# A change to a kernel

A Trainium2 kernel in Tile. Each change is traced through the code before it is run; then its result is given, and at the end why.

## The inputs

From the reference program:

~~~python
kernel_name = 'mk_macaron_d1_jaxref_r8_e16eb8'
_drawn_inputs = setup_inputs
def setup_inputs(seed: int=0):
    np.random.seed(seed)
    _w = jnp.asarray
    def _L0_attn_setup():
        import jax, jax.numpy as jnp
        import numpy as np
        B, S, E, H, G = (2, 256, 256, 16, 4)
        D = E // H
        key = jax.random.key(seed)
        ks = jax.random.split(key, 7)
        scale = 1.0 / np.sqrt(E)
        x = jax.random.normal(ks[0], (B, S, E), dtype=jnp.float32)
        Wq = jax.random.normal(ks[1], (H, E, D), dtype=jnp.float32) * scale
        bq = jax.random.normal(ks[2], (H, D), dtype=jnp.float32) * 0.02
        Wk = jax.random.normal(ks[3], (G, E, D), dtype=jnp.float32) * scale
        bk = jax.random.normal(ks[4], (G, D), dtype=jnp.float32) * 0.02
        Wv = jax.random.normal(ks[5], (G, E, D), dtype=jnp.float32) * scale
        bv = jax.random.normal(ks[6], (G, D), dtype=jnp.float32) * 0.02
        return {'x': x, 'Wq': Wq, 'bq': bq, 'Wk': Wk, 'bk': bk, 'Wv': Wv, 'bv': bv}
    _L0_attn_in = _L0_attn_setup()
    def _L0_ffn_setup():
        import jax, jax.numpy as jnp
        import numpy as np
        D_MODEL = 256
        D_EXPERT = 1024
        EPS = 1e-08
        def ternary_quant(w):
            scale = jnp.mean(jnp.abs(w)) + EPS
            q = jnp.clip(jnp.round(w / scale), -1.0, 1.0) * scale
            return w + jax.lax.stop_gradient(q - w)
        key = jax.random.key(seed)
        k_x, k_up, k_gate, k_down = jax.random.split(key, 4)
        std_in = 1.0 / np.sqrt(D_MODEL)
        std_exp = 1.0 / np.sqrt(D_EXPERT)
        return {'x': jax.random.normal(k_x, (4, 256, D_MODEL), dtype=jnp.float32), 'W_up': jax.random.normal(k_up, (D_EXPERT, D_MODEL), dtype=jnp.float32) * std_in, 'W_gate': jax.random.normal(k_gate, (D_EXPERT, D_MODEL), dtype=jnp.float32) * std_in, 'W_down': jax.random.normal(k_down, (D_MODEL, D_EXPERT), dtype=jnp.float32) * std_exp}
    _L0_ffn_in = _L0_ffn_setup()
    _d = {'L0_attn_x': _L0_attn_in['x'], 'L0_attn_Wq': _L0_attn_in['Wq'], 'L0_attn_bq': _L0_attn_in['bq'], 'L0_attn_Wk': _L0_attn_in['Wk'], 'L0_attn_bk': _L0_attn_in['bk'], 'L0_attn_Wv': _L0_attn_in['Wv'], 'L0_attn_bv': _L0_attn_in['bv'], 'L0_ffn_W_up': _L0_ffn_in['W_up'], 'L0_ffn_W_gate': _L0_ffn_in['W_gate'], 'L0_ffn_W_down': _L0_ffn_in['W_down']}
    _x0 = _d['L0_attn_x']
    _d['L0_attn_x'] = jax.random.normal(jax.random.fold_in(jax.random.key(seed), 1), (16, 256, 256), dtype=_x0.dtype)
    del _x0
    return _d
def setup_inputs(seed=0):
    import zlib
    import numpy as np
    out = dict(_drawn_inputs(seed))
    spreads = {}
    factors = {'L0_attn_bq': 8.0, 'L0_attn_bk': 8.0}
    for name, (base, spread) in spreads.items():
        noise = np.random.default_rng([zlib.crc32(name.encode()), seed]).standard_normal(out[name].shape)
        drawn = base * np.exp(spread * noise) if base else spread * noise
        out[name] = jnp.asarray(drawn.astype(out[name].dtype))
    for name, factor in factors.items():
        out[name] = (out[name] * factor).astype(out[name].dtype)
    return out
~~~

## The kernel

This version passes the check below.

~~~python
from contextlib import ExitStack
import concourse.bass as bass
import concourse.tile as tile
from concourse import mybir
from concourse.masks import make_identity
from concourse._compat import with_exitstack
F32 = mybir.dt.float32
F16 = mybir.dt.float16
BF16 = mybir.dt.bfloat16
I32 = mybir.dt.int32
AF = mybir.ActivationFunctionType
ALU = mybir.AluOpType
AX = mybir.AxisListType
PSUM = bass.MemoryType.PSUM
DRAM = bass.MemoryType.DRAM
P = 128
LN_EPS = 1e-5
TERNARY_EPS = 1e-8
MASK = 61440.0
QTOP = 2.0**12
MROW = 2.0**15
WTOP = 2.0**14
AHEAD = 6
SILU = 4
LAG_NORM = 7.0
DOWN_AT = 3
DOWN_GAP = 2
LAG_DOWN = 3.0
NACT = 2
NCUT = 4
PINF1 = 1
TDA = 0
PINA = 0
PINM = 1
NWARM = 17
NWARM2 = 3
NACT0 = 2
EARLY_F = 3
EARLY_A = 2
LAG_LOAD0 = 12.0
LAG_ROWS0 = 5.0
HP_PARTS = 1000
HP_CAUSAL = 0
HP_NORM = 0
HP_FFN = 0
TD = 2
TDS = 1
DS = 1
C_QUERIES = 14
C_SPLIT = 13
C_TOP = 9
C_MOST = 5
LAG_NORM0 = 10.0
DOWN_AT0 = 5
DOWN_GAP0 = 1
QKV_LEAD = 11
LAG_ANORM = 6.0
LAG_LOAD = 12.0
GAP_PEAK = 1.0
PEAKS = 2
LAG_PARTS = 1.5
LAG_ROWS = 4.0
G1 = 1
G2 = 1
G3 = 1
GAP_EXP = 1.0
LAG_MAX = 5.0
LAG_PROB = 3.0
PACE = 1.2
PACE_START = 10.0
NORM = 1024.0
HALF = NORM / 2
@with_exitstack
def macaron_kernel(
    ctx: ExitStack,
    tc: tile.TileContext,
    x: bass.AP,
    w_upT: bass.AP,
    w_gateT: bass.AP,
    w_downT: bass.AP,
    w_qkv: bass.AP,
    b_qkv: bass.AP,
    out: bass.AP,
):
    nc = tc.nc
    B, S, E = x.shape
    F = w_upT.shape[1]
    G, D = 4, 16
    H = E // D
    EC, FC = E // P, F // P
    TT = 512 // P
    NSB = B * S // 512
    NP = 4
    KP = NP * D
    KR = KP + 32
    U = S // 4
    PLAIN, EVEN, ODD = range(3)
    scale = 1.0 / D**0.5
    assert S == 2 * P and H * D == E
    box = {"in_order": False}
    class Engine:
        def __init__(self, engine):
            self.engine = engine
        def __getattr__(self, name):
            fn = getattr(self.engine, name)
            if not callable(fn):
                return fn
            def issue(*args, **kwargs):
                ins = fn(*args, **kwargs)
                if box["in_order"]:
                    tc.keep_in_program_order(ins)
                return ins
            return issue
    vector, scalar, gpsimd, tensor = (Engine(e) for e in (nc.vector, nc.scalar, nc.gpsimd, nc.tensor))
    x_t = x.rearrange("(n s) (t p) e -> n p (s t) e", s=2, t=2)
    out_t = out.rearrange("(n s) (t p) e -> n p (s t) e", s=2, t=2)
    const = ctx.enter_context(tc.tile_pool(name="const", bufs=1))
    small = ctx.enter_context(tc.tile_pool(name="small", bufs=4))
    psum = ctx.enter_context(tc.tile_pool(name="psum", bufs=8, space=PSUM))
    def bank(shape, name, dtype=F32):
        t = psum.tile([P, 2048 // mybir.dt.size(dtype)], dtype, tag="ps", name=name)
        n = 1
        for d in shape[1:]:
            n *= d
        v = t[: shape[0], :n]
        if len(shape) == 3:
            v = v.rearrange("p (a b) -> p a b", a=shape[1])
        elif len(shape) == 4:
            v = v.rearrange("p (a b c) -> p a b c", a=shape[1], b=shape[2])
        return v
    xs = [const.tile([P, TT, E], F32, tag=f"x{n}", name=f"x{n}") for n in range(NSB)]
    tu = const.tile([P, EC, F], F16, tag="tu", name="tu")
    tg = const.tile([P, EC, F], F16, tag="tg", name="tg")
    td = const.tile([P, FC, E], F16, tag="td", name="td")
    bqkv = const.tile([P, 3], F32, tag="bqkv", name="bqkv")
    wparts = const.tile([P, 2, EC, 3 * P], F16, tag="wparts", name="wparts")
    unscale = const.tile([P, 3], F32, tag="unscale", name="unscale")
    exp_scale = const.tile([P, 1], F32, tag="exp_scale", name="exp_scale")
    fp = ctx.enter_context(tc.tile_pool(name="fp", bufs=3))
    ap_ = ctx.enter_context(tc.tile_pool(name="ap", bufs=2))
    NBUF = 3
    NVAL = 3
    raw = [const.tile([P, H * S // 2], F32, tag=f"Qs{i}", name=f"Qs{i}") for i in range(NBUF)]
    wu = raw[0].rearrange("p (c f) -> p c f", c=EC)
    wg = raw[1].rearrange("p (c f) -> p c f", c=EC)
    wd = raw[2].rearrange("p (c e) -> p c e", c=FC)
    QS = [r.bitcast(F16).rearrange("p (t h q) -> p t h q", t=2, h=H) for r in raw]
    wqkv = ap_.tile([P, 3, 512], F32, tag="pT", name="wqkv", bufs=3)[:, :EC, : 3 * P]
    def load_x(n):
        nc.sync.dma_start(xs[n], x_t[n])
    for s in range(2):
        nc.sync.dma_start(xs[0][:, 2 * s : 2 * s + 2], x_t[0][:, 2 * s : 2 * s + 2])
    for w, w_t in ((wu, w_upT), (wg, w_gateT)):
        for i in range(NCUT):
            cut = slice(i * F // NCUT, (i + 1) * F // NCUT)
            nc.sync.dma_start(w[:, :, cut], w_t.rearrange("(c p) f -> p c f", p=P)[:, :, cut])
    load_x(1)
    nc.sync.dma_start(wd, w_downT.rearrange("(c p) e -> p c e", p=P))
    def load_rest():
        nc.sync.dma_start(wqkv, w_qkv.rearrange("(c p) f -> p c f", p=P))
        nc.sync.dma_start(bqkv, b_qkv)
        for n in range(2, NSB):
            load_x(n)
    ident = const.tile([P, P], F32, tag="ident", name="ident")
    make_identity(nc, ident)
    identh = const.tile([P, P], F16, tag="identh", name="identh")
    ones = const.tile([P, P], F32, tag="ones", name="ones")
    vector.memset(ones, 1.0)
    neg_half = const.tile([P, TT], F32, tag="neg_half", name="neg_half")
    vector.memset(neg_half, -0.5)
    def warm(n, name):
        if n:
            pw = bank([P, P], f"warm_{name}")
            for _ in range(n):
                tensor.matmul(pw, ones, ones, start=True, stop=True)
    def pin(yes, ins):
        if yes:
            tc.keep_in_program_order(ins)
    lnp = ctx.enter_context(tc.tile_pool(name="lnp", bufs=2))
    hp = ctx.enter_context(tc.tile_pool(name="hp", bufs=2))
    dram = ctx.enter_context(tc.tile_pool(name="dram", bufs=2, space=DRAM))
    Ks = [const.tile([KR + 3, G, 3, S], F16, tag=f"ks{i}", name=f"ks{i}") for i in range(NBUF)]
    VT = [const.tile([P, TT, G, 32], F32, tag=f"vt{i}", name=f"vt{i}") for i in range(NVAL)]
    def constant_rows():
        c = ap_.tile([P, 2, 1536], F16, tag="pT", name="constant_rows", bufs=3)
        k, v = c[:, 0, : 3 * S], c[:, 1, :P]
        gpsimd.memset(k[KP:KR], 0.0)
        ku = k[KP:KR].rearrange("p (v u k) -> p v u k", v=3, k=U)
        for which, base in ((EVEN, 0), (ODD, 32)):
            gpsimd.affine_select(
                out=ku[:, which], in_=ku[:, which], pattern=[[0, S // U], [-1, U]],
                compare_op=ALU.is_ge, fill=-MASK, base=base, channel_multiplier=1,
            )
        gpsimd.memset(k[KR : KR + 3], -MROW)
        gpsimd.memset(v[KP:KR], 0.0)
        vj = v[KP:KR].rearrange("p (j b) -> p j b", b=4)
        gpsimd.affine_select(
            out=vj, in_=vj, pattern=[[1, 32], [0, 4]], compare_op=ALU.not_equal,
            fill=MASK, base=0, channel_multiplier=-1,
        )
        box["keys"], box["queries"] = k, v
    def constant_keys():
        for to in Ks:
            nc.sync.dma_start(
                to[KP : KR + 3].rearrange("p g v k -> p g (v k)"),
                box["keys"][KP : KR + 3].unsqueeze(1).to_broadcast([KR + 3 - KP, G, 3 * S]),
            )
    def constant_values():
        for v in VT:
            gpsimd.memset(v, 0.0)
            gpsimd.memset(v[:, :, :, D : D + 1], 1.0)
    def constant_queries():
        for to in QS:
            nc.sync.dma_start(
                to[KP:KR].rearrange("p t h q -> p (t h) q"),
                box["queries"][KP:KR].unsqueeze(1).to_broadcast([32, 2 * H, P]),
            )
    def total(acc, part, first, last):
        tensor.matmul(acc, ones, part, start=first, stop=last)
    def affine(name, acc, factor, eps):
        to = const.tile([P, 1], F32, tag=name, name=name)
        vector.tensor_scalar(to, acc, factor / (E * F), eps, ALU.mult, ALU.add)
        return to
    def half_sign(engine, to, w):
        engine.tensor_scalar(to, w, 0.0, 0.5, ALU.is_ge, ALU.subtract)
    def ternary(t, size, cut, sign):
        vector.scalar_tensor_tensor(t, size, cut, sign, ALU.is_gt, ALU.mult)
    def norm_stages(n, name, factor, finish, early=False):
        xn = lnp.tile([P, TT, E], F32, tag="xn", name=f"xn_{name}", bufs=1)
        mv = small.tile([P, TT, nc.vector.BN_AGGR_DIM], F32, tag="mv", name=f"mv_{name}")
        rstd = small.tile([P, TT], F32, tag="rstd", name=f"rstd_{name}")
        def stats():
            st = small.tile([P, TT, nc.vector.BN_STATS_DIM], F32, tag="st", name=f"st_{name}")
            for t in range(TT):
                pin(PINA if name[0] == "a" else PINF1 if name in ("f0_1", "f0_2") else 0, vector.bn_stats(st[:, t, :], xs[n][:, t, :]))
            for t in range(TT):
                vector.bn_aggr(mv[:, t, :], st[:, t, :])
            ve = small.tile([P, TT], F32, tag="ve", name=f"ve_{name}")
            vector.tensor_scalar(
                ve, mv[:, :, 1], LN_EPS, 1.0 / (factor * factor), ALU.add, ALU.mult
            )
            gpsimd.tensor_tensor(rstd, ve, neg_half, ALU.pow)
        def normalize():
            on_scalar = NACT0 if early else NACT
            shift = small.tile([P, TT], F32, tag="shift", name=f"shift_{name}")
            vector.scalar_tensor_tensor(shift, mv[:, :, 0], -1.0, rstd, ALU.mult, ALU.mult)
            for t in range(TT):
                if t < on_scalar:
                    scalar.activation(
                        xn[:, t, :], xs[n][:, t, :], AF.Identity,
                        bias=shift[:, t : t + 1], scale=rstd[:, t : t + 1],
                    )
                else:
                    vector.tensor_scalar(
                        xn[:, t, :], xs[n][:, t, :], mv[:, t, 0:1], rstd[:, t : t + 1],
                        ALU.subtract, ALU.mult,
                    )
        return [stats, normalize] + [lambda f=f: f(xn) for f in finish]
    def ffn_norm(n, name, tag="xT", early=False):
        parts = lnp.tile([P, 2, EC, TT, P], F16, tag="xparts", name=f"xparts_{name}")
        xT = lnp.tile([P, 2 * EC * TT, P], F16, tag=tag, name=f"xT_{name}", bufs=2 if tag == "xT" else 1)
        def high(xn):
            scalar.copy(parts[:, 0].rearrange("p c t e -> p t c e"), xn.rearrange("p t (c e) -> p t c e", c=EC))
        def low(xn):
            gpsimd.tensor_tensor(
                parts[:, 1].rearrange("p c t e -> p t c e"),
                xn.rearrange("p t (c e) -> p t c e", c=EC),
                parts[:, 0].rearrange("p c t e -> p t c e"), ALU.subtract,
            )
            nc.sync.dma_start(xT, parts.rearrange("p a c t e -> p (a c t e)"), transpose=True)
        view = xT.rearrange("p (a c t) q -> p a c (t q)", a=2, c=EC)
        return view, norm_stages(n, name, NORM, [high, low], early)
    class EarlyNorm:
        def __init__(self, n, name):
            self.n, self.name = n, name
            xT = lnp.tile([P, 2 * EC * TT, P], F16, tag="xT", name=f"xT_{name}")
            self.view = xT.rearrange("p (a c t) q -> p a c (t q)", a=2, c=EC)
            self.xn = lnp.tile([P, TT, E], F32, tag="xn", name=f"xn_{name}", bufs=1)
            self.mv = small.tile([P, TT, nc.vector.BN_AGGR_DIM], F32, tag="mv", name=f"mv_{name}")
            self.rstd = small.tile([P, TT], F32, tag="rstd", name=f"rstd_{name}")
            self.st = small.tile([P, TT, nc.vector.BN_STATS_DIM], F32, tag="st", name=f"st_{name}")
            self.ve = small.tile([P, TT], F32, tag="ve", name=f"ve_{name}")
            self.banks = {}
        def stats(self, tokens):
            for t in tokens:
                vector.bn_stats(self.st[:, t, :], xs[self.n][:, t, :])
        def scales(self, lo, hi):
            for t in range(lo, hi):
                vector.bn_aggr(self.mv[:, t, :], self.st[:, t, :])
            vector.tensor_scalar(
                self.ve[:, lo:hi], self.mv[:, lo:hi, 1], LN_EPS, 1.0 / (NORM * NORM), ALU.add, ALU.mult
            )
            gpsimd.tensor_tensor(self.rstd[:, lo:hi], self.ve[:, lo:hi], neg_half[:, lo:hi], ALU.pow)
        def shift(self, lo, hi):
            self.by = small.tile([P, TT], F32, tag="shift", name=f"shift_{self.name}")
            vector.scalar_tensor_tensor(
                self.by[:, lo:hi], self.mv[:, lo:hi, 0], -1.0, self.rstd[:, lo:hi], ALU.mult, ALU.mult
            )
        def by_vector(self, t):
            vector.tensor_scalar(
                self.xn[:, t, :], xs[self.n][:, t, :], self.mv[:, t, 0:1], self.rstd[:, t : t + 1],
                ALU.subtract, ALU.mult,
            )
        def by_scalar(self, t):
            scalar.activation(
                self.xn[:, t, :], xs[self.n][:, t, :], AF.Identity,
                bias=self.by[:, t : t + 1], scale=self.rstd[:, t : t + 1],
            )
        def transpose(self, c, tokens):
            if c not in self.banks:
                self.banks[c] = bank([P, TT, P], f"xt_{self.name}_{c}")
            for t in tokens:
                tensor.transpose(self.banks[c][:, t, :], self.xn[:, t, c * P : (c + 1) * P], ident)
        def high(self, c):
            scalar.copy(self.view[:, 0, c, :], self.banks[c].rearrange("p t q -> p (t q)"))
        def low(self, c):
            vector.tensor_tensor(
                self.view[:, 1, c, :], self.banks[c].rearrange("p t q -> p (t q)"),
                self.view[:, 0, c, :], ALU.subtract,
            )
    waiting = []
    def later(k, fn):
        waiting.append([k, fn])
    def urgent(yes, fn):
        if not yes:
            return fn
        def wrapped(*args):
            with tc.high_priority(yes):
                fn(*args)
        return wrapped
    def tick():
        nonlocal waiting
        due = []
        keep = []
        for w in waiting:
            w[0] -= 1
            (due if w[0] <= 0 else keep).append(w)
        waiting = keep
        for w in due:
            w[1]()
    def stagger(stages, gaps=None):
        at = 0
        for i, s in enumerate(stages):
            if i == 0:
                s()
            else:
                at += gaps[i - 1] if gaps else 1
                later(at, s)
    scales = {}
    ffn_ready = {}
    def ffn_prepare(key):
        n, p = key
        view, stages = ffn_norm(n, f"f{p}_{n}", early=p == 0 and n < EARLY_F)
        ffn_ready[key] = view
        return stages
    hidden = {}
    def products(key, f, w, acc):
        for c in range(EC):
            for a in range(2):
                tensor.matmul(
                    acc, w[:, c, f * P : (f + 1) * P], ffn_ready[key][:, a, c, :],
                    start=(c == 0 and a == 0), stop=(c == EC - 1 and a == 1),
                )
    class Unit:
        def __init__(self, key, f):
            self.key, self.f = key, f
            self.name = f"{key[1]}_{key[0]}_{f}"
            if f == 0:
                hidden[key] = hp.tile([P, FC, 2, 512], F16, tag="hT", name=f"hT_{key[1]}_{key[0]}")
            self.hT = hidden[key]
        def up(self):
            self.u = bank([P, 512], f"u_{self.name}")
            products(self.key, self.f, tu, self.u)
        def gate(self):
            self.g = bank([P, 512], f"g_{self.name}")
            products(self.key, self.f, tg, self.g)
        def curve(self):
            self.th = fp.tile([P, 512], F32, tag="th", name=f"th_{self.name}")
            if self.key in order[:SILU]:
                scalar.activation(self.th, self.u, AF.Silu, scale=scales["one_u"])
            else:
                scalar.activation(self.th, self.u, AF.Tanh, scale=scales["half_u"])
        def join(self):
            self.h = fp.tile([P, 512], F32, tag="h", name=f"h_{self.name}")
            if self.key in order[:SILU]:
                vector.scalar_tensor_tensor(self.h, self.g, scales["per_u"], self.th, ALU.mult, ALU.mult)
            else:
                tmp = fp.tile([P, 512], F32, tag="tmp", name=f"tmp_{self.name}")
                vector.scalar_tensor_tensor(tmp, self.th, 1.0, self.u, ALU.add, ALU.mult)
                vector.scalar_tensor_tensor(
                    self.h, self.g, 0.25 / (HALF * HALF), tmp, ALU.mult, ALU.mult
                )
        def high(self):
            scalar.copy(self.hT[:, self.f, 0, :], self.h)
        def low(self):
            gpsimd.tensor_tensor(self.hT[:, self.f, 1, :], self.h, self.hT[:, self.f, 0, :], ALU.subtract)
    def ffn_unit(key, f):
        unit = Unit(key, f)
        unit.up()
        unit.gate()
        unit.curve()
        unit.join()
        def split():
            unit.high()
            unit.low()
        later(1, urgent(HP_FFN, split))
    def ffn_down(key, t):
        n, p = key
        hT = hidden[key]
        acc = bank([P, E], f"d_{p}_{n}_{t}")
        for f in range(FC):
            for a in range(2):
                tensor.matmul(
                    acc, hT[:, f, a, t * P : (t + 1) * P], td[:, f, :],
                    start=(f == 0 and a == 0), stop=(f == FC - 1 and a == 1),
                )
        xt = xs[n][:, t, :]
        vector.scalar_tensor_tensor(xt, acc, scales["out"], xt, ALU.mult, ALU.add)
        if p == 1:
            nc.sync.dma_start(out_t[n][:, t, :], xt)
    made = {}
    def attention_prepare(n):
        view, stages = ffn_norm(n, f"a_{n}", "xTa", n < EARLY_A)
        made[n] = {"xT": view}
        return stages
    def project(n, j):
        xT = made[n]["xT"]
        ps = bank([P, 512], f"qkv_{n}_{j}")
        terms = [(a, b, c) for a, b in ((0, 0), (0, 1), (1, 0)) for c in range(EC)]
        for i, (a, b, c) in enumerate(terms):
            tensor.matmul(
                ps, wparts[:, a, c, j * P : (j + 1) * P], xT[:, b, c, :],
                start=(i == 0), stop=(i == len(terms) - 1),
            )
        rows = P if j < 2 else G * D
        full = ap_.tile([P, 512], F32, tag="full", name=f"full_{n}_{j}")
        sp = ap_.tile([P, 2, 512], F16, tag="sp", name=f"sp_{n}_{j}")
        if j < 2:
            to = full.rearrange("p (t j b) -> p t j b", t=TT, b=4)
            src = ps.rearrange("p (t b j) -> p t j b", t=TT, b=4)
        else:
            to, src = full, ps
        scalar.activation(
            to, src, AF.Identity, bias=bqkv[:, j : j + 1], scale=unscale[:, j : j + 1]
        )
        if j == 2:
            made[n]["full"] = full
            dr = dram.tile([KP, G, 512], F16, tag="kd", name=f"kd_{n}")
            made[n]["kd"] = dr
        else:
            dr = dram.tile([KP, H // 2, 512], F16, tag=f"qd{j}", name=f"qd{j}_{n}")
            made[n][f"qd{j}"] = dr
        high = sp[:, 0].rearrange("p (t j b) -> p t j b", t=TT, b=4) if j < 2 else sp[:, 0]
        vector.tensor_scalar(
            high[:rows], src[:rows], unscale[:rows, j : j + 1], bqkv[:rows, j : j + 1], ALU.mult, ALU.add
        )
        def last():
            gpsimd.tensor_tensor(sp[:rows, 1, :], full[:rows], sp[:rows, 0, :], ALU.subtract)
            v = dr.rearrange("(r d) h t -> (d h) r t", r=NP)
            src = sp[:rows]
            if j < 2:
                nc.sync.dma_start(v[:, 0:2], src)
                nc.sync.dma_start(v[:, 2:4], src)
            else:
                for r in range(2):
                    nc.sync.dma_start(
                        v[:, 2 * r : 2 * r + 2], src[:, r : r + 1, :].to_broadcast([rows, 2, 512])
                    )
        later(1, last)
    def values(n):
        vT = made[n]["full"]
        pv = bank([P, TT, G, D], f"v_{n}")
        for t in range(TT):
            tensor.transpose(
                pv[:, t].rearrange("p g d -> p (g d)"),
                vT[G * D :, t * P : (t + 1) * P], ident[G * D :, G * D :],
            )
        vector.tensor_copy(VT[n % NVAL][:, :, :, 0:D], pv)
    def load(q):
        n, s = divmod(q, 2)
        Qs, k = QS[q % NBUF], Ks[q % NBUF][0:KP]
        made[n][s] = Qs
        for j in range(2):
            for t in range(2):
                nc.sync.dma_start(
                    Qs[0:KP, t, j * H // 2 : (j + 1) * H // 2, :],
                    made[n][f"qd{j}"][:, :, s * S + t * P : s * S + (t + 1) * P],
                )
        src = made[n]["kd"][:, :, s * S : (s + 1) * S]
        for which in range(3):
            nc.sync.dma_start(k[:, :, which, :], src)
    peaks = {}
    def peak(q, u):
        n, s = divmod(q, 2)
        Qs = made[n][s].rearrange("p t h (j b) -> p t (h j) b", b=4)
        if u == 0:
            peaks[q] = small.tile([P, 10, 8], F32, tag="tops", name=f"tops_{q}", bufs=2)
        sc = bank([P, 8, U], f"s_{q}_{u}")
        k = Ks[q % NBUF][0:KR]
        def scores(at, g, b):
            c, odd = divmod(b, 2)
            for which, first, n in ((PLAIN, 0, c), (ODD if odd else EVEN, c, 1)):
                if n:
                    tensor.matmul(
                        sc[:, at : at + n, :], Qs[0:KR, b // 4, g * P : (g + 1) * P, b % 4],
                        k[:, g, which, first * U : (first + n) * U], start=True, stop=True,
                    )
                at += n
        if u < 8:
            g, odd = divmod(u, 2)
            scores(0, g, 6 + odd)
            scores(4, g, 4 + odd)
            scores(7, g, odd)
        else:
            for i in range(4):
                scores(2 * i, 2 * (u - 8) + i // 2, 2 + i % 2)
        vector.tensor_reduce(peaks[q][:, u, :], sc, AX.X, ALU.max)
    def peak_parts(q):
        tops = peaks.pop(q)
        pm = bank([P, 2, G * 8], f"peak_{q}")
        pk = pm[:, 0].rearrange("p (t g b) -> p t g b", t=2, g=G)
        each = tops[:, 0:8, :].rearrange("p (g e) k -> p g e k", g=G)
        pairs = tops[:, 8:10, :].rearrange("p a (g e k) -> p (a g) e k", g=2, e=2)
        vector.tensor_reduce(pk[:, 1, :, 2:4], each[:, :, :, 0:4], AX.X, ALU.max)
        vector.tensor_reduce(pk[:, 1, :, 0:2], each[:, :, :, 4:7], AX.X, ALU.max)
        vector.tensor_reduce(pk[:, 0, :, 2:4], pairs, AX.X, ALU.max)
        vector.tensor_reduce(pk[:, 0, :, 0:2], each[:, :, :, 7:8], AX.X, ALU.max)
        r = pm[:, 1]
        parts4 = small.tile([P, 3, 2 * G, 4], F16, tag="pparts", name=f"pparts_{q}")
        parts = parts4.rearrange("p a c b -> p a (c b)")
        p2 = pm[:, 0]
        vector.tensor_scalar(parts[:, 0], p2, 1.0 / MROW, None, ALU.mult)
        vector.scalar_tensor_tensor(r, p2, 1.0 / MROW, parts[:, 0], ALU.mult, ALU.subtract)
        vector.tensor_copy(parts[:, 1], r)
        vector.tensor_tensor(parts[:, 2], r, parts[:, 1], ALU.subtract)
        peaks[q] = parts4
    def peak_rows(q):
        n, s = divmod(q, 2)
        parts = peaks.pop(q)
        pt = bank([6 * G, 4, P], f"pt_{q}", F16)
        for b in range(4):
            tensor.transpose(pt[:, b, :], parts[:, :, :, b].rearrange("p a c -> p (a c)"), identh)
        rows = small.tile([6 * G, 4 * P], F16, tag="prows", name=f"prows_{q}", bufs=1)
        scalar.copy(rows.rearrange("c (p b) -> c p b", b=4), pt.rearrange("c b p -> c p b"))
        scalar.dma_start(
            made[n][s][KR : KR + 3].rearrange("a t (g h) q -> a (t g) (h q)", g=G), rows
        )
    probs = {}
    def exponents(q, g):
        n, s = divmod(q, 2)
        Qs, ks = made[n][s], Ks[q % NBUF]
        pT = ap_.tile([P, 3, 512], F32, tag="pT", name=f"pT_{q}_{g}", bufs=3)
        probs[q, g] = pT
        every = slice(0, KR + 3)
        for u in range(3):
            sc = bank([P, 512], f"st_{q}_{g}_{u}")
            if u < 2:
                keys, mov = ks[every, g, PLAIN, 0:P], Qs[every, u, 4 * g : 4 * g + 4, :]
            else:
                keys, mov = ks[every, g, PLAIN, P:], Qs[every, 1, 4 * g : 4 * g + 4, :]
            tensor.matmul(sc, keys, mov, start=True, stop=True)
            scalar.activation(
                pT[:, u, :].rearrange("p (h b j) -> p h b j", h=4, b=4),
                sc.rearrange("p (h j b) -> p h b j", h=4, b=4), AF.Exp, scale=exp_scale,
            )
        def causal():
            for u in (0, 2):
                v = pT[:, u, :].rearrange("p (h t) -> p h t", h=4)
                gpsimd.affine_select(
                    out=v, in_=v, pattern=[[0, 4], [1, P]], compare_op=ALU.is_ge,
                    fill=0.0, base=0, channel_multiplier=-1,
                )
        later(1, urgent(HP_CAUSAL, causal))
    sums = {}
    def weighted(q, gp):
        n, s = divmod(q, 2)
        v = VT[n % NVAL]
        groups = (2 * gp, 2 * gp + 1)
        pT = [probs.pop((q, g)) for g in groups]
        o = [bank([P, S], f"o_{q}_{g}") for g in groups]
        first = True
        for half in range(2):
            for i2, g in enumerate(groups):
                for i in range(4):
                    at = o[i2][32 * i : 32 * i + 32]
                    moving = pT[i2][:, 2 * half : 2, i * P : (i + 1) * P] if half == 0 else pT[i2][:, 2, i * P : (i + 1) * P]
                    pin(not first, tensor.matmul(
                        at[:, half * P :], v[:, 2 * s + half, g, :], moving,
                        start=half == 0, stop=half == 1, tile_position=(0, 32 * i),
                    ))
                    first = False
        for i2, g in enumerate(groups):
            oT = ap_.tile([P, S], F32, tag="oT", name=f"oT_{q}_{g}", bufs=3)
            scalar.copy(oT, o[i2])
            sums[q, g] = oT
    def attended(q, gp):
        n, s = divmod(q, 2)
        ot = bank([P, 2, 2 * P], f"ot_{q}_{gp}").rearrange("p b (h d) -> p b h d", d=32)
        for gg in range(2):
            oT = sums.pop((q, 2 * gp + gg))
            for b in range(2):
                tensor.transpose(
                    ot[:, b, 4 * gg : 4 * gg + 4, :].rearrange("p h d -> p (h d)"),
                    oT[:, b * P : (b + 1) * P], ident,
                )
        rs = small.tile([P, 2, 8, 1], F32, tag="rs", name=f"rs_{q}_{gp}")
        vector.reciprocal(rs, ot[:, :, :, D : D + 1])
        att = ap_.tile([P, 2, 8, D], F32, tag="att", name=f"att_{q}_{gp}")
        vector.tensor_tensor(att, ot[:, :, :, 0:D], rs.to_broadcast([P, 2, 8, D]), ALU.mult)
        xt = xs[n][:, 2 * s : 2 * s + 2, gp * P : (gp + 1) * P]
        def residual():
            gpsimd.tensor_tensor(xt, xt, att.rearrange("p b h d -> p b (h d)"), ALU.add)
        later(1, residual)
    issued = {}
    clock = 0.0
    class Step:
        def __init__(self, cost, fn, name=None, after=()):
            self.cost, self.fn, self.name, self.after = cost, fn, name, after
        def possible(self):
            return all(e in issued for e, _ in self.after)
        def early(self):
            return max([issued[e] + lag - clock for e, lag in self.after], default=0.0)
    def issue(step):
        nonlocal clock
        step.fn()
        clock += step.cost
        if step.name is not None:
            issued[step.name] = clock
        tick()
    order = [(n, 0) for n in range(AHEAD)]
    for n in range(NSB):
        order.append((n, 1))
        if n + AHEAD < NSB:
            order.append((n + AHEAD, 0))
    def ffn_chain():
        steps = []
        for i, key in enumerate(order):
            if i == 0:
                continue
            mine = [
                Step(1.73, lambda key=key, f=f: ffn_unit(key, f), ("unit", key, f),
                     [(("norm", key), LAG_NORM)] if f == 0 else [])
                for f in range(FC)
            ]
            steps += mine
        for i, key in enumerate(order):
            n, p = key
            at = 8 * i + 4 * i
            for t in range(TT):
                down_at, down_gap = (DOWN_AT, DOWN_GAP) if i else (DOWN_AT0, DOWN_GAP0)
                steps.insert(
                    min(at + (down_at + down_gap * t if i + 1 < len(order) else t), len(steps)),
                    Step(1.75, lambda t=t, k=key: ffn_down(k, t), ("down", n, p, t),
                         [(("unit", key, FC - 1), LAG_DOWN)]),
                )
        return steps
    def prepares():
        steps = []
        for i, key in enumerate(order[1:]):
            if i == 0:
                continue
            n, p = key
            def go(key=key, i=i):
                stages = [urgent(HP_NORM, x) for x in ffn_prepare(key)]
                stagger(stages + [lambda: issued.setdefault(("norm", key), clock)], [G1, G2, G3, 1])
            need = [(("unit", order[i], 1), 0.0)]
            if p == 1:
                need.append((("attended", 2 * n + 1, 1), 0.5))
            steps.append(Step(0.0, go, None, need))
        return steps
    def qkv_chain():
        steps = []
        for n in range(NSB):
            def norm(n=n):
                stages = attention_prepare(n)
                stagger(stages + [lambda: issued.setdefault(("anorm", n), clock)], [G1, G2, G3, 1])
            need = [(("down", n, 0, TT - 1), 1.0)]
            if n > 1:
                need.append((("load", 2 * n - 3), 0.0))
            if n >= NVAL:
                need.append((("weighted", 2 * (n - NVAL) + 1, 1), 0.0))
            at = 8 * n - QKV_LEAD
            if at >= 0:
                need.append((("exponents", at // 4, at % 4), 0.0))
            steps.append(Step(0.0, norm, None, need))
            for j in (2, 0, 1):
                steps.append(Step(
                    1.3, lambda j=j, n=n: project(n, j), ("project", n, j), [(("anorm", n), LAG_NORM if n else LAG_NORM0)]
                ))
            steps.append(Step(0.2, lambda n=n: values(n), ("values", n), [(("project", n, 2), 2.0)]))
        return steps
    def load_chain():
        steps = []
        for q in range(2 * NSB):
            need = [(("project", q // 2, 1), 3.0)]
            if q >= NBUF:
                need.append((("exponents", q - NBUF, 3), 0.0))
            steps.append(Step(0.0, lambda q=q: load(q), ("load", q), need))
        return steps
    def peak_chain():
        steps = []
        for q in range(2 * NSB):
            for u in range(0, 10, PEAKS):
                need = [(("peak", q, u - PEAKS), GAP_PEAK)] if u else [(("load", q), LAG_LOAD if q else LAG_LOAD0)]
                if q >= 2 and u == 0:
                    need.append((("exponents", q - 2, 3), 0.0))
                def some(q=q, u=u):
                    for i in range(PEAKS):
                        peak(q, u + i)
                steps.append(Step(0.23 * PEAKS, some, ("peak", q, u), need))
            steps.append(Step(
                0.0, lambda q=q: urgent(HP_PARTS, peak_parts)(q), ("parts", q), [(("peak", q, 10 - PEAKS), LAG_PARTS)]
            ))
            steps.append(Step(0.22, lambda q=q: peak_rows(q), ("rows", q), [(("parts", q), LAG_ROWS if q else LAG_ROWS0)]))
        return steps
    def sequence_chain():
        steps = []
        for q in range(2 * NSB):
            e = [
                Step(0.66, lambda q=q, g=g: exponents(q, g), ("exponents", q, g),
                     [(("exponents", q, g - 1), GAP_EXP)] if g else
                     [(("rows", q), LAG_MAX), (("values", q // 2), 0.0)])
                for g in range(4)
            ]
            w = [
                Step(1.64, lambda q=q, gp=gp: weighted(q, gp), ("weighted", q, gp),
                     [(("exponents", q, 2 * gp + 1), LAG_PROB)])
                for gp in range(2)
            ]
            a = [
                Step(0.43, lambda q=q, h=h: attended(q, h), ("attended", q, h),
                     [(("weighted", q, h), 1.2)])
                for h in range(2)
            ]
            steps.append([e[0], e[1], e[2], w[0], e[3], a[0], w[1], a[1]])
        flat = []
        for q, mine in enumerate(steps):
            flat += mine
        for q in range(1, 2 * NSB):
            i = 8 * q
            flat[i - 2 : i + 1] = [flat[i], flat[i - 2], flat[i - 1]]
        return flat
    def run(f, chains):
        done = FC * 1.73
        tf = done + sum(s.cost for s in f) - 40.0
        ta = sum(s.cost for c in chains for s in c)
        df, da = done, 0.0
        while f or any(chains):
            ready = [c for c in chains if c and c[0].possible()]
            due = [c for c in ready if c[0].early() <= 0.0]
            if due and da / ta <= (df - PACE_START) / tf * PACE:
                da += due[0][0].cost
                issue(due[0].pop(0))
            elif f and f[0].possible() and f[0].early() <= 0.0:
                df += f[0].cost
                issue(f.pop(0))
            else:
                if f and f[0].possible():
                    ready.append(f)
                if due:
                    best = due[0]
                elif ready:
                    best = min(ready, key=lambda c: c[0].early())
                else:
                    assert waiting, "no step can be issued"
                    tick()
                    continue
                if best is f:
                    df += best[0].cost
                else:
                    da += best[0].cost
                issue(best.pop(0))
    def cut_w(w, lo, hi):
        return w[:, :, lo * P : hi * P]
    sizes = hp.tile([P, FC, 2, 512], F16, tag="hT", name="sizes").rearrange("p f a t -> p (f a t)").bitcast(F32)
    size_u, size_g = (
        sizes[:, i * EC * F : (i + 1) * EC * F].rearrange("p (c f) -> p c f", c=EC) for i in range(2)
    )
    def signs(name, shape):
        t = lnp.tile([P, 2, EC, TT, P], F16, tag="xparts", name=f"signs_{name}")
        t = t.rearrange("p a c t e -> p (a c t e)")
        return t.rearrange("p (c f) -> p c f", c=shape)
    sign_u, sign_g = signs("u", EC), signs("g", EC)
    part_u = small.tile([P, 5], F32, tag="part", name="part_u")
    part_g = small.tile([P, 4], F32, tag="part", name="part_g")
    def sum_by_scalar(size, w, part, i, lo, hi):
        scalar.activation(cut_w(size, lo, hi), cut_w(w, lo, hi), AF.Abs, accum_out=part[:, i : i + 1])
    def sum_by_vector(w, part, i, lo, hi):
        vector.tensor_reduce(
            part[:, i : i + 1], cut_w(w, lo, hi), AX.XY, ALU.add, apply_absolute_value=True
        )
    def u_sign(engine, lo, hi):
        half_sign(engine, cut_w(sign_u, lo, hi), cut_w(wu, lo, hi))
    def g_sign(engine, lo, hi):
        half_sign(engine, cut_w(sign_g, lo, hi), cut_w(wg, lo, hi))
    def u_ternary(lo, hi):
        ternary(cut_w(tu, lo, hi), cut_w(size_u, lo, hi), cuts["u"], cut_w(sign_u, lo, hi))
    def g_ternary(lo, hi):
        ternary(cut_w(tg, lo, hi), cut_w(size_g, lo, hi), cuts["g"], cut_w(sign_g, lo, hi))
    cuts = {}
    box["in_order"] = True
    one = small.tile([P, 1], F32, tag="one", name="one", bufs=1)
    vector.memset(one, 0.0)
    scalar.activation(one, one, AF.Silu)
    constant_values()
    constant_rows()
    warm(NWARM, "start")
    first = EarlyNorm(0, "first")
    ffn_ready[order[0]] = first.view
    for half in range(2):
        first.stats((2 * half, 2 * half + 1))
        first.scales(2 * half, 2 * half + 2)
    for i in range(3):
        sum_by_scalar(size_u, wu, part_u, i, 2 * i, 2 * i + 2)
    sum_by_scalar(size_u, wu, part_u, 3, 6, 7)
    first.by_vector(0)
    first.by_vector(1)
    u_sign(vector, 0, 1)
    sum_by_vector(wu, part_u, 4, 7, 8)
    first.by_vector(2)
    first.by_vector(3)
    u_sign(gpsimd, 1, 2)
    g_sign(gpsimd, 0, 2)
    u_sign(gpsimd, 2, 4)
    g_sign(gpsimd, 2, 4)
    all_u = bank([P, 1], "all_u")
    for i in range(3):
        total(all_u, part_u[:, i : i + 1], i == 0, False)
    for c in range(EC):
        first.transpose(c, (0, 1))
    for i in range(3, 5):
        total(all_u, part_u[:, i : i + 1], False, i == 4)
    for c in range(EC):
        first.transpose(c, (2, 3))
    cuts["u"] = affine("cut_u", all_u, 0.5, 0.5 * TERNARY_EPS)
    u_ternary(0, 1)
    u_ternary(1, 2)
    for c in range(EC):
        first.high(c)
        first.low(c)
    units = {}
    units[0], units[1] = Unit(order[0], 0), Unit(order[0], 1)
    pair = [bank([P, 512], f"u_first_{f}") for f in range(2)]
    for c in range(EC):
        for a in range(2):
            for f in range(2):
                tensor.matmul(
                    pair[f], tu[:, c, f * P : (f + 1) * P], first.view[:, a, c, :],
                    start=(c == 0 and a == 0), stop=(c == EC - 1 and a == 1),
                )
    for f in range(2):
        units[f].u = pair[f]
    for i in range(2):
        sum_by_scalar(size_g, wg, part_g, i, 2 * i, 2 * i + 2)
    for i in range(2, 4):
        sum_by_vector(wg, part_g, i, 2 * i, 2 * i + 2)
    all_g = bank([P, 1], "all_g")
    for i in range(4):
        total(all_g, part_g[:, i : i + 1], i == 0, i == 3)
    scales["one_u"] = affine("one_u", all_u, 1.0 / HALF, TERNARY_EPS / HALF)
    units[0].curve()
    units[1].curve()
    per_u = affine("per_u", all_u, 2.0 * HALF, 2.0 * HALF * TERNARY_EPS)
    vector.reciprocal(per_u, per_u)
    scales["per_u"] = per_u
    scales["half_u"] = affine("half_u", all_u, 0.5 / HALF, 0.5 * TERNARY_EPS / HALF)
    out_scale = affine("out_scale", all_u, 2.0, 2.0 * TERNARY_EPS)
    cuts["g"] = affine("cut_g", all_g, 0.5, 0.5 * TERNARY_EPS)
    g_ternary(0, 1)
    g_ternary(1, 2)
    s_g = affine("s_g", all_g, 1.0, TERNARY_EPS)
    warm(NWARM2, "second")
    units[0].gate()
    units[1].gate()
    u_ternary(2, 4)
    second = EarlyNorm(1, "second")
    ffn_ready[order[1]] = second.view
    def size_by_scalar(size, w, lo, hi):
        scalar.activation(cut_w(size, lo, hi), cut_w(w, lo, hi), AF.Abs)
    def next_up(f):
        units[f] = Unit(order[0], f)
        units[f].up()
        units[f].curve()
    def split(f):
        units[f].high()
        units[f].low()
    units[0].join()
    size_by_scalar(size_g, wg, 4, 6)
    split(0)
    u_sign(gpsimd, 4, 6)
    next_up(2)
    g_ternary(2, 4)
    next_up(3)
    units[1].join()
    split(1)
    g_sign(gpsimd, 4, 6)
    units[2].gate()
    u_ternary(4, 6)
    units[3].gate()
    second.stats((0, 1))
    next_up(4)
    units[2].join()
    size_by_scalar(size_g, wg, 6, 8)
    size_by_scalar(size_u, wu, 7, 8)
    split(2)
    u_sign(gpsimd, 6, 8)
    second.stats((2, 3))
    second.scales(0, 4)
    g_ternary(4, 6)
    next_up(5)
    units[3].join()
    split(3)
    g_sign(gpsimd, 6, 8)
    units[4].gate()
    u_ternary(6, 8)
    units[4].join()
    split(4)
    next_up(6)
    units[5].gate()
    second.shift(0, 2)
    second.by_scalar(0)
    second.by_vector(2)
    second.by_scalar(1)
    second.by_vector(3)
    g_ternary(6, 8)
    units[5].join()
    split(5)
    next_up(7)
    for c in range(EC):
        second.transpose(c, range(TT))
    units[6].gate()
    second.high(0)
    second.low(0)
    units[6].join()
    second.high(1)
    second.low(1)
    split(6)
    units[7].gate()
    units[7].join()
    split(7)
    vector.tensor_copy(identh, ident)
    box["in_order"] = False
    vector.tensor_tensor(out_scale, out_scale, s_g, ALU.mult)
    for f in range(FC):
        issued["unit", order[0], f] = 0.0
    issued["norm", order[0]] = issued["norm", order[1]] = -99.0
    def ternary_down_sums():
        part = small.tile([P, 2], F32, tag="part", name="part_d")
        sign = signs("d", FC)
        for i in range(4):
            rows = slice(2 * i, 2 * i + 2)
            half_sign(gpsimd, sign[:, rows], wd[:, rows])
        for i in range(2):
            rows = slice(4 * i, 4 * i + 4)
            scalar.activation(wd[:, rows], wd[:, rows], AF.Abs, accum_out=part[:, i : i + 1])
        box["part_d"], box["sign_d"] = part, sign
    def ternary_down_scale():
        all_d = bank([P, 1], "all_d")
        for i in range(2):
            total(all_d, box["part_d"][:, i : i + 1], i == 0, i == 1)
        cuts["d"] = affine("cut_d", all_d, 0.5, 0.5 * TERNARY_EPS)
        s_d = affine("s_d", all_d, 1.0, TERNARY_EPS)
        vector.tensor_tensor(out_scale, out_scale, s_d, ALU.mult)
        scales["out"] = out_scale
    def ternary_down(i):
        rows = slice(2 * i, 2 * i + 2)
        ternary(td[:, rows], wd[:, rows], cuts["d"], box["sign_d"][:, rows])
    columns = ((0, E), (E, E + G * D), (E + G * D, E + 2 * G * D))
    def projections_most():
        most = small.tile([P, 5], F32, tag="most", name="most")
        gpsimd.memset(most[:, 4:5], 0.0)
        for i, (lo, hi) in enumerate(columns):
            ins = vector.tensor_reduce(
                most[:, i : i + 1], wqkv[:, :, lo:hi], AX.XY, ALU.max, apply_absolute_value=True
            )
            pin(PINM, ins)
        pin(PINM, vector.tensor_reduce(
            most[:, 3:4], bqkv[:, 0:2], AX.X, ALU.max, apply_absolute_value=True
        ))
        pin(PINM, vector.tensor_reduce(
            most[: G * D, 4:5], bqkv[: G * D, 2:3], AX.X, ALU.max, apply_absolute_value=True
        ))
        box["most"] = most
    def projections_top():
        mt = bank([5, P], "mt")
        tensor.transpose(mt, box["most"], ident)
        top = small.tile([5, 1], F32, tag="top", name="top")
        vector.tensor_reduce(top, mt, AX.X, ALU.max)
        diag = small.tile([5, 5], F32, tag="diag", name="diag")
        vector.tensor_scalar(diag, ident[0:5, 0:5], top, None, ALU.mult)
        box["diag"] = diag
    def projections_split():
        every = bank([P, 5], "every")
        tensor.matmul(every, ones[0:5, :], box["diag"], start=True, stop=True)
        power = small.tile([P, 5], F32, tag="power", name="power")
        vector.tensor_scalar(power[:, 0:3], every[:, 0:3], 2.0**-100, None, ALU.max)
        vector.tensor_copy(power[:, 3:5], every[:, 3:5])
        vector.scalar_tensor_tensor(
            power[:, 3:5], power[:, 0:2], float(E), power[:, 3:5], ALU.mult, ALU.add
        )
        vector.tensor_scalar(power[:, 3:5], power[:, 3:5], 2.0**-40, None, ALU.max)
        bits = small.tile([P, 5], I32, tag="bits", name="bits")
        gpsimd.memset(bits, 0x7F800000)
        vector.tensor_tensor(power.bitcast(I32), power.bitcast(I32), bits, ALU.bitwise_and)
        up = small.tile([P, 5], F32, tag="up", name="up")
        vector.reciprocal(up, power)
        vector.tensor_scalar(up[:, 0:3], up[:, 0:3], WTOP, None, ALU.mult)
        vector.tensor_scalar(up[:, 3:5], up[:, 3:5], QTOP, None, ALU.mult)
        for i, (lo, hi) in enumerate(columns):
            w = wqkv[:, :, lo:hi]
            scalar.activation(w, w, AF.Identity, scale=up[:, i : i + 1])
        vector.tensor_copy(wparts[:, 0], wqkv)
        gpsimd.tensor_tensor(wparts[:, 1], wqkv, wparts[:, 0], ALU.subtract)
        down = 1.0 / (WTOP * NORM)
        keys, values = slice(0, G * D), slice(G * D, 2 * G * D)
        for j in range(2):
            vector.scalar_tensor_tensor(
                unscale[:, j : j + 1], power[:, 0:1], down, up[:, 3:4], ALU.mult, ALU.mult
            )
        vector.scalar_tensor_tensor(
            unscale[keys, 2:3], power[keys, 1:2], down, up[keys, 4:5], ALU.mult, ALU.mult
        )
        vector.tensor_scalar(unscale[values, 2:3], power[values, 2:3], down, None, ALU.mult)
        vector.tensor_scalar(bqkv[:, 0:2], bqkv[:, 0:2], up[:, 3:4], None, ALU.mult)
        vector.tensor_scalar(bqkv[keys, 2:3], bqkv[keys, 2:3], up[keys, 4:5], None, ALU.mult)
        vector.scalar_tensor_tensor(
            exp_scale, power[:, 3:4], scale / (QTOP * QTOP), power[:, 4:5], ALU.mult, ALU.mult
        )
    load_rest()
    constant_keys()
    f = ffn_chain()
    for at, fn in (
        (C_QUERIES, constant_queries), (C_SPLIT, projections_split), (C_TOP, projections_top), (C_MOST, projections_most),
        (TD + 3 * DS, lambda: ternary_down(3)), (TD + 2 * DS, lambda: ternary_down(2)), (TD + DS, lambda: ternary_down(1)),
        (TD, lambda: ternary_down(0)), (TDS, ternary_down_scale), (TDA, ternary_down_sums),
    ):
        f.insert(at, Step(0.0, fn))
    run(f, [prepares(), load_chain(), sequence_chain(), peak_chain(), qkv_chain()])
    while waiting:
        tick()
def kernel(
    L0_attn_x, L0_attn_Wq, L0_attn_bq, L0_attn_Wk, L0_attn_bk, L0_attn_Wv, L0_attn_bv,
    L0_ffn_W_up, L0_ffn_W_gate, L0_ffn_W_down,
):
    import numpy as np
    import concourse.bacc as bacc
    from concourse.bass_utils import run_bass_kernel_spmd
    x, wq, bq, wk, bk, wv, bv, w_up, w_gate, w_down = (
        np.asarray(a)
        for a in (
            L0_attn_x, L0_attn_Wq, L0_attn_bq, L0_attn_Wk, L0_attn_bk, L0_attn_Wv, L0_attn_bv,
            L0_ffn_W_up, L0_ffn_W_gate, L0_ffn_W_down,
        )
    )
    H, E, D = wq.shape
    G = wk.shape[0]
    q = wq.reshape(2, H // 2, E, D).transpose(2, 0, 3, 1)
    k = wk.transpose(1, 2, 0)
    v = wv.transpose(1, 0, 2)
    w_qkv = np.concatenate([q.reshape(E, -1), k.reshape(E, -1), v.reshape(E, -1)], axis=1)
    b_q = bq.reshape(2, H // 2, D).transpose(0, 2, 1)
    b_qkv = np.concatenate([b_q.reshape(-1), bk.T.reshape(-1), bv.reshape(-1)]).reshape(3, -1).T
    given = {
        "x": x, "w_upT": w_up.T, "w_gateT": w_gate.T, "w_downT": w_down.T,
        "w_qkv": w_qkv, "b_qkv": b_qkv,
    }
    nc = bacc.Bacc("TRN2", target_bir_lowering=False, num_devices=1)
    arrays, args = {}, []
    for name, a in given.items():
        a = np.ascontiguousarray(a)
        arrays[f"in_{name}"] = a
        args.append(
            nc.dram_tensor(f"in_{name}", a.shape, mybir.dt.from_np(a.dtype), kind="ExternalInput").ap()
        )
    args.append(nc.dram_tensor("out_0", x.shape, F32, kind="ExternalOutput").ap())
    with tile.TileContext(nc, schedule_with_timeline_sim=True) as tc:
        macaron_kernel(tc, *args)
    r = run_bass_kernel_spmd(nc, [arrays], core_ids=[0])
    return r.results[0]["out_0"]
~~~

## The check

Each version is built for the chip and then run in the instruction-level simulator with its race detector on. The run must end, and the outputs must be finite and agree with the reference within bounds. A version can fail by a data race, a semaphore race, a deadlock, NaN or inf, wrong values, a read of memory that it has not written, or a refusal by the build. The simulator fills memory that was never written with NaN and refuses most reads of bytes that still belong to an earlier tile. Tile gives a tile its slot at its first write; tiles of one tag take their slots in the order in which the code first writes them, while other ready work may be reordered; a deadlock over slots is found when the kernel is built.

## Change 1, to the kernel above

~~~diff
--- before.py
+++ after.py
@@ -28,7 +28,7 @@
 LAG_DOWN = 3.0
 NACT = 2
 NCUT = 4
-PINF1 = 1
+PINF1 = 0
 TDA = 0
 PINA = 0
 PINM = 1
@@ -657,7 +657,7 @@
     def prepares():
         steps = []
         for i, key in enumerate(order[1:]):
-            if i == 0:
+            if i < 2:
                 continue
             n, p = key
             def go(key=key, i=i):
@@ -938,12 +938,16 @@
     units[7].gate()
     units[7].join()
     split(7)
+    third = ffn_prepare(order[2])
+    third[0]()
     vector.tensor_copy(identh, ident)
     box["in_order"] = False
+    for stage in third[1:]:
+        stage()
     vector.tensor_tensor(out_scale, out_scale, s_g, ALU.mult)
     for f in range(FC):
         issued["unit", order[0], f] = 0.0
-    issued["norm", order[0]] = issued["norm", order[1]] = -99.0
+    issued["norm", order[0]] = issued["norm", order[1]] = issued["norm", order[2]] = -99.0
     def ternary_down_sums():
         part = small.tile([P, 2], F32, tag="part", name="part_d")
         sign = signs("d", FC)
~~~

### Trace

1. The diff, hunk by hunk.
 - `PINF1 = 0`: the `pin` on the `bn_stats` of `f0_1` and `f0_2` goes.
 - `if i < 2`: `prepares()` no longer emits the step for `order[2]`.
 - `third = ffn_prepare(order[2])` and `third[0]()`: allocates `xn`, `mv`, `rstd`, `xparts`, `xT`, and issues `stats` while `in_order` is True.
 - `for stage in third[1:]`: issues `normalize`, `high`, `low` at once, out of order mode.
 - `issued["norm", order[2]] = -99.0`: replaces the stamp that the dropped step set.

2. Which block is it? `NSB = 16*256/512 = 8` and `AHEAD = 6`, so `order` begins (0,0), (1,0), (2,0). `order[2]` is (2,0), so n = 2, p = 0, name `f0_2`, and `early` is `0 == 0 and 2 < EARLY_F = 3`, True.

3. Does the chain skip the right step? `enumerate(order[1:])` gives i = 0 for (1,0), i = 1 for (2,0), i = 2 for (3,0). Skipping i < 2 drops only (2,0) in addition. A middle trip, i = 2, still needs `("unit", order[2], 1)`, which `ffn_chain` issues. The first unit of (2,0) needs `("norm", order[2])`, now stamped by hand, and `ffn_ready[(2,0)]` is set in `ffn_prepare`. Scheduling names are consistent.

4. Does `PINF1 = 0` lose an order? `f0_1` is produced by `EarlyNorm`, which never calls that `pin`. For `f0_2`, the `vector` wrapper calls `keep_in_program_order` itself, because `box["in_order"]` is True at `third[0]()`. Nothing is lost.

5. Tags: can the earlier allocation block?
 - `xparts`, 2 slots: `signs("u")`, `signs("g")`, then `parts` of `f0_2`, then `signs("d")`. The first is last read by `u_ternary(6, 8)`, the second by `g_ternary(6, 8)`; both are issued before `third`. `parts` of `f0_2` is released by its transposing DMA, so `f0_3` can follow.
 - `xT`, 2 slots: `first`, `second`, then `f0_2`, which takes the slot of `first` after `units[7].gate()`, also already issued.
 - `xn`, 1 slot: `second` is last read by its `transpose` calls, issued before.
 No slot cycle appears here.

6. Operands: `bn_stats` on VectorE, `pow` on gpsimd, `Identity` on ScalarE and the DMA with `transpose=True` on `nc.sync` are the same SBUF forms used for later blocks. The matmuls of (2,0) read fp16 `xT`. No new kind of operand arises.

7. Who writes `xs[2]` before `third[0]()` reads it? The first new read is `vector.bn_stats(st[:, t, :], xs[n][:, t, :])` with n = 2, t = 0..3. Loads of `xs`, in code order:
 - `nc.sync.dma_start(xs[0][:, 2 * s : 2 * s + 2], ...)` for s = 0, 1: only `xs[0]`.
 - `load_x(1)`: only `xs[1]`.
 - `def load_rest()` holds `for n in range(2, NSB): load_x(n)`, that is 2..7. This is a definition; it issues nothing there.
 - The call `load_rest()` stands after `projections_split` is defined, immediately before `constant_keys()` and `f = ffn_chain()`.
 The added code stands right after `split(7)`, well above that call. Between the two no line writes `xs[2]`; the only other writers are `ffn_down` and `residual`, reached inside `run`, later still.

8. Could dependency tracking repair this by moving the load forward? Tile derives RAW, WAR and WAW from the order in which the code makes accesses. A read traced before the write becomes a WAR edge: the load must wait for the reads. So the order is fixed the wrong way round. All of `stats` and `normalize` (t = 0, 1 by `scalar.activation`, t = 2, 3 by `vector.tensor_scalar`) read `xs[2]` before its DMA.

9. What do those bytes hold? `xs[2]` is a `const` tile under its own tag `x2`, so no earlier tile of that tag filled it, and its slot is given only at its first write, which has not happened when `bn_stats` is traced. In the original program the step for (2,0) came from `run`, after `load_rest()`, so the read had its data.

10. Weighing. The read of unwritten `xs[2]` occurs on every schedule and precedes any consequence: NaN in `mv`, `rstd`, `xn` and the outputs of block 2 would only follow from it. A refusal by the builder for the unplaced tile would be the same fault seen earlier. Slots, names and operands otherwise closed. The forecast is a failure by reading memory not yet written, first at `bn_stats` of `f0_2`.

Verdict before the run: it reads memory that it has not written, or goes out of bounds (chance of passing: 3 in 100).

### Result

The version read memory that it had not written, or went out of bounds.

~~~text
RuntimeError: Attempt to read data for sbuf tensor x2_66 (id: 8) accessed memory that's uninitialized
~~~

## Trying a fix

Steps 7 and 8 found this fault. Tensor `x2_66` in the message is the tile `xs[2]`, tag `x2`, read by `bn_stats` in `third[0]()` ahead of `load_rest()`. Block 2's load must precede that read in the code, exactly once; its place among the opening loads supplies this.

~~~diff
--- before.py
+++ after.py
@@ -157,8 +157,9 @@
     load_x(1)
     nc.sync.dma_start(wd, w_downT.rearrange("(c p) e -> p c e", p=P))
+    load_x(2)
     def load_rest():
         nc.sync.dma_start(wqkv, w_qkv.rearrange("(c p) f -> p c f", p=P))
         nc.sync.dma_start(bqkv, b_qkv)
-        for n in range(2, NSB):
+        for n in range(3, NSB):
             load_x(n)
     ident = const.tile([P, P], F32, tag="ident", name="ident")
~~~

With `load_x(2)` traced first, `bn_stats` becomes a read after a write and waits for the DMA. `load_rest()` starts at 3, so no block is loaded twice or missed. `xs[2]` has its own tag, so no space is added. The two `xparts` and two `xT` slots have finished readers. The remaining risk is a slot deadlock from the different step order in `run`; it looks small. Chance of passing: 90 in 100.

The patched version passed the check.

The run bears out that there is no slot deadlock; the patched version was not run on a chip. The patch cures the fault and keeps the change; it only puts block 2's load ahead of `wqkv` and `bqkv`. A `load_x(2)` directly before `third` would also do.

"exactly once": a second load would rewrite the same values before any update. "two `xT` slots have finished readers": only the slot of `first` has; `second` is read in `run`.

## Why change 1 failed

The rule comes from the code and Tile's tracking of accesses: a tile's load must be traced before its first read, because a load traced later becomes a write that waits for that read. Before the change this norm was started by `prepares()` inside `run`, which follows the call of `load_rest()`.

The result would be wrong on a chip too (not run): block 2's normalised input would come from leftover bytes, by the order of the code.

The trace in hindsight. The forecast was right. Step 7 decided it, by placing the call and not the definition of `load_rest()`. Step 8 rightly ruled out that Tile would move the load ahead of the reads.

The result bears on the doubt left in step 10, whether the builder would refuse the unplaced tile: the message is a refused read, not a space or operand refusal, though it does not say at which stage it was raised. As for the slot argument of step 5, the patched version keeps the same early `xparts`, `xT` and `xn` allocations and ends.

To carry over. When a step is hoisted out of a scheduled chain into earlier straight-line code, find the call, not the definition, that issues the load of every tile it reads, and check that this call precedes the new place in code order.
